# A change to a kernel

A Trainium2 kernel in raw Bass. Each change is traced through the code before it is run; then its result is given, and at the end why.

## The inputs

From the reference program:

~~~python
kernel_name = 'mk_recurrent_d2_jaxref_r8_b607f4'
~~~

The reference program's inputs, by name, type and shape:

~~~text
L0_attn_x: float32 [8, 512, 128]
L0_attn_w_qkv: float32 [128, 384]
L0_attn_b_qkv: float32 [384]
L0_attn_w_proj: float32 [128, 128]
L0_attn_b_proj: float32 [128]
L0_ffn_router_w: float32 [128, 8]
L0_ffn_w1: float32 [8, 128, 352]
L0_ffn_v1: float32 [8, 128, 352]
L0_ffn_w2: float32 [8, 352, 128]
L0_ffn_bias: float32 [128]
L1_attn_Wq: float32 [128, 128]
L1_attn_Wk: float32 [128, 128]
L1_attn_Wv: float32 [128, 128]
L1_attn_Wc: float32 [128, 128]
L1_attn_Ltri: float32 [16, 8, 8]
L1_ffn_Wr: float32 [128, 8]
L1_ffn_br: float32 [8]
L1_ffn_Wi: float32 [8, 128, 512]
L1_ffn_bi: float32 [8, 512]
L1_ffn_Wg: float32 [8, 128, 512]
L1_ffn_bg: float32 [8, 512]
L1_ffn_Wo: float32 [8, 512, 128]
L1_ffn_bo: float32 [8, 128]
L1_ffn_gamma: float32 [8, 128]
L1_ffn_beta: float32 [8, 128]
~~~

## The kernel

This version passes the check below. Parts that the changes do not touch are left out, as marked.

~~~python
from contextlib import ExitStack
import concourse.bass as bass
from concourse import mybir
F32 = mybir.dt.float32
F32R = mybir.dt.float32r
BF16 = mybir.dt.bfloat16
I32 = mybir.dt.int32
U32 = mybir.dt.uint32
ALU = mybir.AluOpType
ACT = mybir.ActivationFunctionType
AX = mybir.AxisListType.X
P = 128
EXPERTS = 8
SEQS = 8
SEQ = 512
QT = SEQ // P
TOK_TILES = SEQS * QT
# ... lines 18 to 25 stand in the diff
def build(nc, x, w_qkv, b_qkv, w_proj, b_proj, router_w, w1, v1, w2, ffn_bias,
          Wq, Wk, Wv, Wc, Ltri, Wr, br, Wi, bi, Wg, bg, Wo, bo, gamma, beta, out):
    D = x.shape[2]
    F0 = w1.shape[2]
    F1 = Wi.shape[2]
    SCALE = float(HD) ** -0.5
    CH = [[(0, 128), (128, 128), (256, F0 - 256)], [(c * 128, 128) for c in range(F1 // 128)]]
    DX = D + 2
    slots_x = [nc.dram_tensor(f"slots_x{L}", [TILES * TILE, DX], F32, kind="Internal").ap() for L in range(2)]
    TOKENS, TOKEN_ROW = SEQS * SEQ, TILES * TILE
# ... lines 36 to 38 left out
    q_halves = nc.dram_tensor("q_halves", [SEQS, HEADS, 32, SEQ], F32, kind="Internal").ap()
    k_halves = nc.dram_tensor("k_halves", [SEQS, HEADS, 32, SEQ], F32, kind="Internal").ap()
    ctx = ExitStack()
    with ctx:
        def sb(name, shape, dt=F32):
            return ctx.enter_context(nc.sbuf_tensor(name, shape, dt))
        def sem(name):
            return ctx.enter_context(nc.semaphore(name))
        ps = ctx.enter_context(nc.psum_tensor("ps", [P, 8, 512], F32))
        xres = sb("xres", [P, TOK_TILES, D])
        xn = sb("xn", [P, TOK_TILES, DX])
        attn = sb("attn", [P, TOK_TILES, D])
        xT_hi = sb("xT_hi", [P, SEQS, SEQ], F32R)
        xT_lo = sb("xT_lo", [P, SEQS, SEQ], F32R)
        ident = sb("ident", [P, P])
        before = sb("before", [P, P], BF16)
        ones_b = sb("ones_b", [P, 1], BF16)
        before64 = sb("before64", [CHOICES, CHOICES])
        ones64 = sb("ones64", [CHOICES, P])
# ... lines 58 to 64 stand in the diff
        one_row = sb("one_row", [1, P])
        cols = sb("cols", [P, 3])
        kmask = sb("kmask", [P, 4])
        krows = sb("krows", [P, 1])
        bproj_bc = sb("bproj_bc", [P, D])
        fbias_bc = sb("fbias_bc", [P, D])
        br_bc = sb("br_bc", [P, EXPERTS])
        bqkv_row = sb("bqkv_row", [1, 3 * D])
# ... lines 73 to 97 left out
        top = sb("top", [P, TOK_TILES, 2])
        pick = sb("pick", [P, TOK_TILES, EXPERTS])
        kmax = sb("kmax", [P, TOK_TILES])
        lmax = sb("lmax", [P, TOK_TILES])
        hot = sb("hot", [P, TOK_TILES, 2, EXPERTS])
        hot_b = sb("hot_b", [P, TOK_TILES, 2, EXPERTS], BF16)
        wsel = sb("wsel", [P, TOK_TILES, 2])
# ... lines 105 to 110 stand in the diff
        posw = sb("posw", [P, CHOICES, EXPERTS])
        posf = sb("posf", [P, CHOICES])
        pos = sb("pos", [P, CHOICES], U32)
        ecmp = sb("ecmp", [1, TILES, EXPERTS - 1])
        eidf = sb("eidf", [1, TILES])
        eid = sb("eid", [1, TILES], I32)
        tree = sb("tree", [P, CHOICES, 6])
        rden = sb("rden", [P, QT, 4])
# ... lines 119 to 133 stand in the diff
            def take(*shape, dt=F32):
                count[0] += 1
                return space.enter_context(nc.sbuf_tensor(f"stage{len(stages)}_{count[0]}", [P, *shape], dt)
                                           )[tuple([slice(None)] * (1 + len(shape)))]
            stages.append(space)
            return take, lambda *shape: take(*shape, dt=F32R)
        stages = []
        take, take_r = stage()
        NZ = TILES * TILE // P
        SLOT_PARTS = [(a, min(a + 12, NZ)) for a in range(0, NZ, 12)]
        N_SLOT = 16 * len(SLOT_PARTS)
        LOADS_AT, LOADS = 12 * SEQ, 8 * F1 + 14 * D + 8 * DX
        zeros = take(NZ, DX)
        stages[-1].close()
        take, take_r = stage()
        probs = take(2, 4, SEQ)
        vT = take(SEQ)
        o_sb = take(SEQ)
        onorm = take(QT, D)
        onT = take(SEQ)
        raw = take(2, F1)
        raw_halves = take_r(2, 2, F1)
        take(NZ * DX - 18 * SEQ)
        Hi = take_r(2, SEQ)
        Lo = take_r(2, SEQ)
        vaug = take(2, QT, HEADS, 32)
        Ks = take_r(GROUPS, SEQ)
        Qs = take_r(GROUPS, SEQ)
        stages[-1].close()
        take, take_r = stage()
        stages[-1].close()
        take, take_r = stage()
        xs = take_r(4, 2, P)
        qkv = take(4, 3, D)
        qT = take(4, P)
        state = take(8, D)
        y1 = take(4, D)
        y1T = take(2, P)
        take(LOADS_AT + LOADS - 38 * P)
        kv = take(4, HEADS, HD, HD)
        qkv_sum = take(HEADS, HD, HD)
        stages[-1].close()
        take, take_r = stage()
        gT_hi = take_r(2, TILE)
        gT_lo = take_r(2, TILE)
# ... lines 179 to 192 stand in the diff
        yg = take(4, 2, QT, D)
        zg = take(2, QT, D)
        sg = take(2, QT, D)
        stages[-1].close()
        ld_x = [sem(f"ld_x{n}") for n in range(3)]
        ld_a = sem("ld_a")
        ld_b = sem("ld_b")
# ... lines 200 to 219 left out
        gT_mm, ghi_set, glo_set = two("gT_mm"), two("ghi_set"), two("glo_set")
        gate_mm, up_mm, act_set = two("gate_mm"), two("up_mm"), two("act_set")
        h_set, down_mm, y_read = two("h_set"), two("down_mm"), two("y_read")
        xb_set, y_set = sem("xb_set"), (None, sem("y_set1"))
        est_chain, evar_set, erstd_set, xhat_set = (
            sem("est_chain"), sem("evar_set"), sem("erstd_set"), sem("xhat_set"))
        rows_go = sem("rows_go")
        shift_set = sem("shift_set")
        y_stored = [[sem(f"y_stored{L}{r}") for r in range(2)] for L in range(2)]
        gathered = [sem(f"gathered{n}") for n in range(4)]
        z_ready, silu_set, x_set = two("z_ready"), two("silu_set"), two("x_set")
        rows_weighted, gated_set = sem("rows_weighted"), sem("gated_set")
# ... lines 232 to 248 left out
        sum_mm, weigh_set, y1_set, y1T_mm, y1T_set, out1_mm, attn1_set = (
            sem("sum_mm"), sem("weigh_set"), sem("y1_set"), sem("y1T_mm"), sem("y1T_set"),
            sem("out1_mm"), sem("attn1_set"))
        def spread(ap, axis, shape):
            return ap.unsqueeze(axis).to_broadcast(shape)
# ... lines 254 to 257 left out
        def split3(pe, out_ap, w_hi_ap, w_lo_ap, x_hi_ap, x_lo_ap, start=True, stop=True):
            pe.matmul(out_ap, w_hi_ap, x_hi_ap, start=start, stop=False)
            pe.matmul(out_ap, w_hi_ap, x_lo_ap, start=False, stop=False)
            return pe.matmul(out_ap, w_lo_ap, x_hi_ap, start=False, stop=stop)
# ... lines 262 to 280 left out
        def load_output(eng, b, n):
            at = TOKEN_ROW + n * TOKENS + b * SEQ
            eng.dma_start(yg[:, b % 4, n, :, :], token_y[at:at + SEQ, :].rearrange("(t p) d -> p t d", p=P)
# ... lines 284 to 286 left out
        def outer_product(eng, s):
            four = [P, HEADS, HD, HD]
            by_head = qkv[:, s % 4, :, :].rearrange("p n (h r) -> p n h r", r=HD)
            return eng.tensor_tensor(kv[:, s % 4, :, :, :], spread(by_head[:, 1, :, :], 2, four),
                                     spread(by_head[:, 2, :, :], 3, four), ALU.mult)
# ... lines 292 to 311 left out
        def _(sp):
# ... lines 313 to 372 left out
            def expert_loads(L, first=False):
# ... lines 374 to 378 left out
                def load_up(i, r, e=None):
                    e = expert_of(i) if e is None else e
                    sp.dma_start(wu[:, r, :, 0:2 * F].bitcast(F32),
                                 halves_w[L][bass.ds(e, 1), :, :, :].rearrange("a p h n -> (a p) h n")
                                 ).then_inc(up_in[L][r], 16)
                def load_x(i, r, e=None):
                    sp.dma_start(xg[:, r, :, :].rearrange("p k d -> p (k d)"),
                                 slots_x[L][bass.ds(i * TILE, TILE), :].rearrange("(p k) d -> p (k d)", p=P)
# ... lines 387 to 389 left out
                def load_bo(r, e):
                    sp.dma_start(bo_row[:, r, :], bo[bass.ds(e, 1), :].to_broadcast([P, D])).then_inc(xg_in[1][r], 16)
                def load_down(i, r, e=None):
                    e = expert_of(i) if e is None else e
                    wd = down[bass.ds(e, 1), :, :].rearrange("a f n -> (a f) n")
                    if L == 0:
                        sp.dma_start(wdn[:, r, 0:2, :],
                                     wd[0:2 * P, :].rearrange("(c p) n -> p c n", p=P)).then_inc(dn_in[L][r], 16)
                        sp.dma_start(wdn[0:F - 2 * P, r, 2, :], wd[2 * P:F, :]).then_inc(dn_in[L][r], 16)
                    else:
                        sp.dma_start(wdn[:, r, :, :],
# ... lines 401 to 426 left out
                def refill(i, r, down=True):
# ... lines 428 to 434 left out
                    if L == 1:
                        sp.wait_ge(xb_set, i + 1)
# ... lines 437 to 445 left out
                    refill(k * 2, 0)
                    refill(k * 2 + 1, 1)
                refill(TILES - 3, 0)
                sp.wait_ge(down_mm[L], (TILES - 2) * nch)
                load_down(TILES - 1, 0)
                if L == 1:
                    sp.wait_ge(y_set[1], TILES - 2)
# ... lines 453 to 459 stand in the diff
                    load_output(sp, b, 0)
            def store_out(b):
                sp.wait_ge(x_set[1], b + 1)
                sp.dma_start(out[b, :, :].rearrange("(t p) d -> p t d", p=P),
                             xres[:, QT * b:QT * (b + 1), :]).then_inc(stored, 16)
            expert_loads(0, first=True)
            expert_loads(0)
# ... lines 467 to 487 left out
        def _(pool):
# ... lines 489 to 497 left out
            fill(half[:, :], -0.5)
# ... lines 499 to 501 left out
            def keep(ap, pattern, base, mult, op=ALU.is_ge, fill_with=0.0):
                pool.affine_select(out=ap, in_=ap, compare_op=op, fill=fill_with, base=base,
                                   pattern=pattern, channel_multiplier=mult).then_inc(pool_con, 1)
            keep(ident[:, :], [[-1, P]], 0, 1, ALU.not_equal, 1.0)
            keep(before[:, :], [[1, P]], -1, -1)
            keep(before64[:, :], [[1, CHOICES]], -1, -1)
            keep(causal[:, :], [[1, P]], 0, -1)
# ... lines 509 to 515 stand in the diff
            keep(kmask[:, :], [[-32, 4]], -24, 1)
            pool.wait_ge(pool_con, 19)
            keep(kmask[:, :], [[32, 4]], 25, -1)
            def clear(n):
                a, b = SLOT_PARTS[n]
                pool.memset(zeros[:, a:b, :], 0.0).then_inc(zero_set, 1)
            clear(0)
            def empty_slots():
                pool.wait_ge(halves_out, 96)
                pool.wait_ge(zero_set, len(SLOT_PARTS))
                pool.iota(zeros[:, :, D:D + 1], [[1, NZ], [0, 1]], base=0, channel_multiplier=NZ,
# ... lines 527 to 531 left out
            def copy_slots():
                for n, (a, b) in enumerate(SLOT_PARTS):
                    pool.wait_ge(slots_zero, N_SLOT + 16 * n)
                    pool.dma_start(slots_x[1].rearrange("(p a) d -> p (a d)", p=P)[:, a * DX:b * DX],
                                   slots_x[0].rearrange("(p a) d -> p (a d)", p=P)[:, a * DX:b * DX]
                                   ).then_inc(slots_zero, 16)
            links = [26]
            def link(ins):
                ins.then_inc(pool_con, 1)
                links[0] += 1
                pool.wait_ge(pool_con, links[0])
            def routing():
# ... lines 544 to 546 left out
                pool.tensor_tensor(carry[:, :, :], spread(before64[:, :], 2, C3), spread(tot[:, :], 1, C3),
                                   ALU.mult).then_inc(carry_set[0], 1)
                pool.wait_ge(hot_set[0], 2)
                link(pool.tensor_tensor(posw[:, :, :], posw[:, :, :], spread(off[:, :], 1, W3), ALU.add))
                link(pool.tensor_tensor(posw[:, :, :], posw[:, :, :],
                                        hot[:, :, :, :].rearrange("p t k e -> p (t k) e"), ALU.mult))
                link(pool.tensor_tensor(tree[:, :, 0:4], posw[:, :, 0:4], posw[:, :, 4:8], ALU.add))
                link(pool.tensor_tensor(tree[:, :, 4:6], tree[:, :, 0:2], tree[:, :, 2:4], ALU.add))
                link(pool.tensor_tensor(posf[:, :], tree[:, :, 4], tree[:, :, 5], ALU.add))
# ... lines 556 to 558 left out
            def diagonal_weights():
                pool.wait_ge(ld_b, 16 * N_B)
                pool.tensor_copy(ldiag[:, :, :], spread(ltri[:, :], 1, [P, HEADS, HD])).then_inc(pool_con, 1)
# ... lines 562 to 598 left out
            def token_root(L, b):
                t = slice(b * QT, (b + 1) * QT)
                pool.wait_ge(veps_set[L], b + 1)
                pool.tensor_tensor(rstd[:, t], veps[:, t], half[:, t], ALU.pow).then_inc(rstd_set[L], 1)
# ... lines 603 to 606 left out
            def norm_and_scatter(L):
# ... lines 608 to 613 left out
                for n in range(2):
# ... lines 615 to 617 left out
                    pool.iota(xn[:, :, D:D + 1], [[P, TOK_TILES], [0, 1]], base=TOKEN_ROW + n * TOKENS, channel_multiplier=1,
                              allow_small_or_imprecise_dtypes=True).then_inc(row_set, 1)
                    pool.wait_ge(pos_set[L], 1)
                    pool.tensor_copy(xn[:, :, D + 1:DX], wsel[:, :, n:n + 1]).then_inc(row_set, 1)
# ... lines 622 to 631 left out
                            piece = n * (TOK_TILES // 2) + t // 2
                            if piece >= 5:
                                pool.wait_ge(onorm_set, piece - 4)
                            split_piece(piece)
            def experts(L):
                def add_bias(i, r, k):
                    pool.wait_ge(xg_in[L][r], (k + 1) * 32)
# ... lines 639 to 662 stand in the diff
                            out=token_y, out_offset=bass.IndirectOffsetOnAxis(ap=ids_now[:, r, q:q + 1], axis=0),
                            in_=ysb[:, r, q, :], in_offset=None).then_inc(y_stored[L][r], 16)
                if L == 0:
                    def rows(i, r):
                        rows_of_tile(i, r)
                        scatter(i, r)
                    rows(0, 0)
                    for i in (2, 3):
                        rows(i - 1, 1 - i % 2)
                    for k in range(2, TILES // 2):
                        for r in range(2):
                            rows(k * 2 + r - 1, 1 - r)
# ... lines 675 to 681 stand in the diff
                    add_bias(i, r, k)
                    rows = not (isinstance(i, int) and i < 2)
                    if rows:
                        rows_of_tile(i - 2, r)
# ... lines 686 to 692 stand in the diff
                for k in range(2, TILES // 2):
                    for r in range(2):
                        tile(k * 2 + r, r, k)
                tile(TILES - 1, 0, TILES // 2)
                rows_of_tile(TILES - 2, 1)
# ... lines 698 to 705 stand in the diff
                if b + 1 < len(SLOT_PARTS):
                    clear(b + 1)
            diagonal_weights()
            empty_slots()
            pool.memset(vaug[:, :, :, :, HD:HD + 1], 1.0).then_inc(vaug_const, 1)
            routing()
            norm_and_scatter(0)
# ... lines 713 to 721 left out
        def _(pe):
# ... lines 723 to 781 left out
            def totals(L, bank):
                pe.wait_ge(hot_set[L], 1)
                for e in range(EXPERTS):
                    mm = pe.matmul(ps[0:CHOICES, bank, e:e + 1],
# ... lines 786 to 788 left out
            def positions(L, bank, col, pbank):
                pe.wait_ge(carry_set[L], 2 - L)
                pe.matmul(ps[:, bank, col:col + EXPERTS], ones64[:, :], tot[:, :], start=True, stop=True)
# ... lines 792 to 797 left out
            def attend(u, g, b, now):
                v, g2 = u + 2, (g + 2) % GROUPS
                for t in range(4):
# ... lines 801 to 862 left out
                    if t == 2:
# ... lines 864 to 872 left out
                        if g == 3 and now.load:
# ... lines 874 to 878 left out
                            split3(pe, ps[:, 6, :], wq_hi[:, 2, :], wq_lo[:, 2, :], seq_of(xT_hi, b + 1),
# ... lines 880 to 898 left out
            def project(which, b, bank):
                split3(pe, ps[:, bank, :], wq_hi[:, which, :], wq_lo[:, which, :],
# ... lines 901 to 906 left out
                mm.then_inc(pv_mm, 1)
            def experts(L):
                F = (F0, F1)[L]
                nch = len(CH[L])
                last = nch - 1
                def turn(i, r, k):
                    pe.wait_ge(xg_in[L][r], (k + 1) * (16, 32)[L])
# ... lines 914 to 920 stand in the diff
                    n, par = i * nch + f, (r * nch + f) % 2
                    at, M = CH[L][f]
                    if f == 0:
                        pe.wait_ge(ghi_set[L], i + 1)
                        pe.wait_ge(glo_set[L], i + 1)
                        pe.wait_ge(up_in[L][r], (k + 1) * 16)
                    for bank, col, done, free in ((1, 0, gate_mm, act_set), (2, F, up_mm, (h_set, act_set)[L])):
# ... lines 928 to 934 stand in the diff
                    M = CH[L][f][1]
                    pe.wait_ge(h_set[L], n + 1)
                    if f == 0:
# ... lines 938 to 946 stand in the diff
                    for f in range(nch):
                        if f < last:
                            up(i, r, f + 1, k, fresh=fresh and r == 0 and f + 1 < 2)
                        elif more:
                            up(i + 1, 1 - r, 0, k + r)
                        if f == 0 and more:
                            turn(i + 1, 1 - r, k + r)
# ... lines 954 to 962 left out
            def chunk(m, s, k, now):
                if now(3):
# ... lines 965 to 969 left out
                    bank = ps[:, 4, 0:3 * D]
                    pe.matmul(bank, xs[:, r, 0, :], w[0], start=True, stop=False)
                    pe.matmul(bank, xs[:, r, 0, :], w[1], start=False, stop=False)
                    pe.matmul(bank, xs[:, r, 1, :], w[0], start=False, stop=True).then_inc(qkv_mm, 1)
# ... lines 974 to 1029 left out
        def _(act):
            ident_f, copy_f = ACT.Identity, ACT.Copy
            def high_tokens(L, b):
                act.wait_ge(tp_done[L], b + 1)
                act.activation(xT_hi[:, b, :], ps[:, turned_bank(L, b), :], copy_f).then_inc(xhi_set[L], 1)
# ... lines 1035 to 1037 left out
            def high_half(b, o, bank):
# ... lines 1039 to 1041 left out
                act.activation(Hi[:, 1 - o, :], ps[:, bank, :], ident_f, bias=cols[:, 1 - o:2 - o]).then_inc(hi_set, 1)
            def attend(u, g, b, now):
                for t in range(4):
                    for j in range(4):
                        i = t * 4 + j
                        if now.main:
# ... lines 1048 to 1050 left out
                            act.activation(probs[:, t % 2, j, :], ps[:, 2 + bank_of(i), :], ACT.Exp,
                                           scale=SCALE).then_inc(exp_set, 1)
                        if isinstance(u, int) and u == -1 and (t, j) == (0, 3):
                            act.wait_ge(tot_mm[0], 1)
                            act.activation(tot[:, :], ps[0:CHOICES, 2, 0:EXPERTS], copy_f).then_inc(carry_set[0], 1)
                        if isinstance(u, int) and u == -1 and (t, j) == (1, 3):
                            act.wait_ge(pos_mm[0], 1)
                            act.activation(off[:, :], ps[:, 3, 0:EXPERTS], copy_f)
                            act.activation(posw[:, :, :].rearrange("p c e -> p (c e)"), ps[:, 4, :], copy_f
                                           ).then_inc(e_set[0], 1)
                        if (t, j) == (0, 3) and now.tail:
                            act.wait_ge(pv_mm, u * 4)
                            act.activation(o_sb, ps[:, 5, :], copy_f).then_inc(o_read, 1)
                        if (t, j) == (0, 3) and now.low:
# ... lines 1065 to 1067 left out
                            act.activation(m_hi[:, (g + 1) % 2, :], ps[0:16, 6, 0:P], copy_f).then_inc(mhi_set, 1)
# ... lines 1069 to 1073 left out
                        if (t, j) == (2, 3) and g == 0 and now.tail:
                            act.wait_ge(onT_mm, b)
                            act.activation(onT, ps[:, 6, :], copy_f).then_inc(onT_set, 1)
                        if (t, j) == (3, 3) and now.next:
                            high_half(b + 2, 1, 6)
                        if (t, j) == (3, 3) and g == 3 and now.load:
                            act.wait_ge(vtp_mm, b + 2)
                            act.activation(vaug[:, now.load_even, :, :, 0:HD],
                                           ps[:, 6, :].rearrange("p (t h r) -> p t h r", t=QT, r=HD),
                                           copy_f).then_inc(vaug_set, 1)
            def experts(L):
# ... lines 1085 to 1091 stand in the diff
                        if L == 1 and f == 0:
                            act.wait_ge(dn_in[L][r], (k + 1) * 16 * NDN[L])
                        if not (first and r == 0 and f < 2):
# ... lines 1095 to 1113 stand in the diff
                        act.activation(ysb[:, r, q, :], ysb[:, r, q, :], copy_f, scale=wnow[:, r, q:q + 1]
                                       ).then_inc(rows_weighted, 1)
                high_rows(0, 0)
                tile(0, 0, 0, first=True)
                tile(1, 1, 0, first=True)
                for k in range(1, TILES // 2):
                    tile(k * 2, 0, k)
# ... lines 1121 to 1127 stand in the diff
                    if now(-1):
                        act.wait_ge(weigh_set, m)
                    act.activation(qkv[:, (s + 3) % 4, :, :].rearrange("p n d -> p (n d)"),
                                   ps[:, 4, 0:3 * D], copy_f).then_inc(qkv_set, 1)
                if now(-3):
                    b, c = chunk_of(s - 3, k)
                    t = b * QT + c
                    act.wait_ge(out1_mm, m - 2)
                    act.activation(attn[:, t, :] if isinstance(t, int) else
                                   attn[:, bass.ds(t, 1), :].rearrange("p a d -> p (a d)"),
                                   ps[:, 5, P:2 * P], copy_f).then_inc(attn1_set, 1)
                if now(1):
# ... lines 1140 to 1142 left out
                    act.activation(qT[:, (s + 1) % 4, :], ps[:, 5, 0:P], copy_f).then_inc(qT_set, 1)
                if now(-2):
# ... lines 1145 to 1147 left out
                    act.activation(y1T[:, s % 2, :], ps[:, 6, 0:P], copy_f).then_inc(y1T_set, 1)
            def normed(L, b):
                act.wait_ge(shift_set, L * SEQS + b + 1)
                if L == 1:
                    act.wait_ge(scattered[0], 16 * CHOICES)
                for t in range(b * QT, (b + 1) * QT):
                    ins = act.activation(xn[:, t, 0:D], xres[:, t, :], ident_f, scale=rstd[:, t:t + 1],
                                         bias=shift[:, t:t + 1])
# ... lines 1156 to 1162 stand in the diff
                r = b % 2
                act.wait_ge(z_ready[L], b + 1)
                if b + 4 < SEQS:
                    load_output(act, b + 4, 1)
                if b >= 2:
                    act.wait_ge(x_set[L], b - 1)
                act.activation(sg[:, r, :, :], zg[:, r, :, :], ACT.Silu).then_inc(silu_set[L], 1)
            for b in range(SEQS + 1):
# ... lines 1171 to 1174 left out
                if b < GROUPS:
                    act.activation(Ks[:, b, :], krows[:, :].to_broadcast([P, SEQ]), copy_f).then_inc(ks_const, 1)
# ... lines 1177 to 1188 left out
            act.activation(rden[:, 0, 0:1], half[:, 0:1], ACT.Silu)
# ... lines 1190 to 1204 left out
            act.activation(rden[:, 0, 0:1], half[:, 0:1], ACT.Silu)
# ... lines 1206 to 1208 left out
        def _(dve):
            links = [0]
            def link(ins):
                ins.then_inc(dve_chain, 1)
                links[0] += 1
                dve.wait_ge(dve_chain, links[0])
# ... lines 1215 to 1240 left out
            def statistics(L, b):
# ... lines 1242 to 1249 left out
                dve.tensor_scalar(veps[:, t], mv[:, t, 1], EPS_LN, None, ALU.add).then_inc(veps_set[L], 1)
# ... lines 1251 to 1261 left out
            def sums(L):
                dve.wait_ge(logit_mm[L], SEQS)
                dve.wait_ge(pool_con, 19)
                link(dve.tensor_reduce(logits[:, :, :], ps[:, 2, :].rearrange("p (t n e) -> p t e n", n=2, e=EXPERTS),
                                       AX, ALU.add))
                if L == 1:
                    link(dve.tensor_tensor(logits[:, :, :], logits[:, :, :], spread(br_bc[:, :], 1, S3), ALU.add))
                link(dve.tensor_reduce(lmax[:, :], logits[:, :, :], AX, ALU.max))
                dve.tensor_tensor(logits[:, :, :], logits[:, :, :], spread(lmax[:, :], 2, S3),
                                  ALU.subtract).then_inc(z_set[L], 1)
            def first_candidates(L):
                dve.wait_ge(z_set[L], 1)
                link(dve.scalar_tensor_tensor(pick[:, :, :], logits[:, :, :], 0.0, spread(key8[:, :], 1, S3),
                                              ALU.is_ge, ALU.mult))
            def second_candidates():
                link(dve.tensor_reduce(top[:, :, 1], elog[:, :, :], AX, ALU.max))
                link(dve.tensor_tensor(pick[:, :, :], elog[:, :, :], spread(top[:, :, 1], 2, S3), ALU.is_ge))
                link(dve.tensor_tensor(pick[:, :, :], pick[:, :, :], spread(key8[:, :], 1, S3), ALU.mult))
            def choice(k):
                link(dve.tensor_reduce(kmax[:, :], pick[:, :, :], AX, ALU.max))
                link(dve.tensor_tensor(hot[:, :, k, :], pick[:, :, :], spread(kmax[:, :], 2, S3), ALU.is_equal))
            def first_out(L):
                dve.wait_ge(e_set[L], 1)
                if L == 0:
                    link(dve.tensor_reduce(esum[:, :], elog[:, :, :], AX, ALU.add))
                link(dve.scalar_tensor_tensor(elog[:, :, :], hot[:, :, 0, :], -2.0, elog[:, :, :], ALU.mult, ALU.add))
            def choice_weights(L):
                dve.tensor_copy(hot_b[:, :, :, :], hot[:, :, :, :]).then_inc(hot_set[L], 1)
                if L == 1:
                    link(dve.tensor_scalar(esum[:, :], top[:, :, 1], 1.0, None, ALU.add))
# ... lines 1292 to 1301 left out
            def choices_between(t, j):
# ... lines 1303 to 1307 left out
                if (t, j) == (1, 1):
                    first_out(0)
                if (t, j) == (1, 3):
                    second_candidates()
                if (t, j) == (2, 2):
                    choice(1)
                if (t, j) == (3, 1):
# ... lines 1315 to 1322 stand in the diff
            def tile_experts():
                N3 = [1, TILES, EXPERTS - 1]
                link(dve.tensor_tensor(ecmp[:, :, :], spread(first[0:1, 1:EXPERTS], 1, N3),
                                       spread(tile_no[:, :], 2, N3), ALU.is_le))
                return dve.tensor_reduce(eidf[:, :], ecmp[:, :, :], AX, ALU.add)
            def routing(L):
                choices(L)
# ... lines 1330 to 1332 left out
                dve.tensor_tensor(carry[:, :, :], spread(before64[:, :], 2, C3), spread(tot[:, :], 1, C3),
# ... lines 1334 to 1336 left out
                link(dve.tensor_copy(off[:, :], ps[:, 6, EXPERTS:2 * EXPERTS]))
                first_tiles()
                W3 = [P, CHOICES, EXPERTS]
                link(dve.tensor_tensor(posw[:, :, :], ps[:, 0, :].rearrange("p (c e) -> p c e", e=EXPERTS),
                                       spread(off[:, :], 1, W3), ALU.add))
                link(dve.tensor_tensor(posw[:, :, :], posw[:, :, :],
                                       hot[:, :, :, :].rearrange("p t k e -> p (t k) e"), ALU.mult))
                link(dve.tensor_reduce(posf[:, :], posw[:, :, :], AX, ALU.add))
# ... lines 1345 to 1349 left out
            def low_half(b, o, bank):
                dve.wait_ge(hi_set, b * 2 + (o + 1))
                dve.scalar_tensor_tensor(Lo[:, 1 - o, :], ps[:, bank, :], cols[:, 1 - o:2 - o],
                                         Hi[:, 1 - o, :].bitcast(F32), ALU.add, ALU.subtract).then_inc(lo_set, 1)
            def attend(u, g, b, now):
                gt, v = (g + 3) % GROUPS, u + 2
                for t in range(4):
                    for j in range(4):
                        i = t * 4 + j
                        if now.max:
                            dve.wait_ge(s_mm, v * 16 + (i + 1))
                            at = max_head(j) * 4 + t
                            dve.tensor_reduce(nmax[:, g % 2, at:at + 1], ps[:, (0, 1, 7)[bank_of(i)], :], AX, ALU.max,
# ... lines 1363 to 1381 left out
                        if (t, j) == (1, 3) and now.tail:
# ... lines 1383 to 1385 left out
                            dve.wait_ge(rden_set, u)
                            dve.tensor_tensor(onorm[:, :, 32 * gt:32 * gt + 32].rearrange("p q (j r) -> p q j r", j=4),
                                              turned[:, :, :, 0:HD], spread(rden[:, :, :], 3, [P, QT, 4, HD]),
                                              ALU.mult).then_inc(onorm_set, 1)
                        if (t, j) == (3, 3) and g == 0 and now.tail:
                            dve.wait_ge(out_mm, b)
                            dve.tensor_tensor(rows_of(attn, b - 1), ps[:, 6, :].rearrange("p (q d) -> p q d", q=QT),
# ... lines 1393 to 1398 stand in the diff
                    if not (isinstance(i, int) and i < 2):
                        dve.wait_ge(y_read[L], i - 1)
                    dve.tensor_copy(wrow[:, r, :], xg[:, r, :, D + 1])
# ... lines 1402 to 1450 stand in the diff
                def normalize(i, r, k):
                    y = res[:, r, :, :]
# ... lines 1453 to 1460 stand in the diff
                def tile(i, r, k, first=False, last=False):
                    for f in range(nch):
                        n, par, M = i * nch + f, (r * nch + f) % 2, CH[L][f][1]
                        dve.wait_ge(act_set[L], n + 1)
                        if not (first and r == 0 and f < 2):
# ... lines 1466 to 1472 stand in the diff
                                                     ALU.add, ALU.mult).then_inc(h_set[L], 1)
                        if L == 0 and f == 0 and not (first and r == 0):
                            weighted(i - 1, 1 - r, k - 1 + r)
                        if f == 1 and not last:
                            low_rows(i + 1, 1 - r)
                        if L == 1 and not (first and r == 0):
                            endings = ((residual,), (variance,), (center,), (normalize,))
                            if last:
# ... lines 1481 to 1489 left out
                tile(TILES - 1, 0, TILES // 2, last=True)
                if L == 0:
                    weighted(TILES - 1, 0, TILES // 2)
# ... lines 1493 to 1495 left out
            def chunk(m, s, k, now):
# ... lines 1497 to 1508 left out
                if now(0):
# ... lines 1510 to 1512 left out
                    bank = 2 * (s % 2)
                    sums = ps[:, bank:bank + 2, :].rearrange("p n (h e d) -> p (n h) e d", e=HD, d=HD)
                    q = qkv[:, s % 4, 0, :].rearrange("p (h d) -> p h d", d=HD)
                    dve.tensor_tensor(qkv_sum, sums, spread(q, 2, [P, HEADS, HD, HD]), ALU.mult
# ... lines 1517 to 1527 left out
                    dve.tensor_reduce(y1[:, s % 4, :].rearrange("p (h e) -> p h e", e=HD), qkv_sum, AX, ALU.add
                                      ).then_inc(y1_set, 1)
            def combine(L):
                def weigh(b):
# ... lines 1532 to 1535 left out
                    dve.tensor_tensor(zg[:, r, :, :], yg[:, b % 4, 0, :, :], yg[:, b % 4, 1, :, :], ALU.add
# ... lines 1537 to 1545 left out
                def add(b):
# ... lines 1547 to 1549 left out
                    ins = dve.tensor_tensor(rows_of(xres, b), rows_of(xres, b), sg[:, r, :, :], ALU.add)
                    ins.then_inc(x_set[L], 1)
                if L == 1:
                    for b in range(SEQS + 2):
                        if b < SEQS:
                            weigh(b)
                        if b >= 2:
                            add(b - 2)
# ... lines 1558 to 1560 left out
                for b in range(SEQS + 3):
# ... lines 1562 to 1565 left out
                    if 1 <= b < SEQS + 1:
                        if b == 1:
                            product(0)
                        add(b - 1)
# ... lines 1570 to 1575 left out
            dve.tensor_reduce(krows[:, :], kmask[:, :], AX, ALU.add).then_inc(setup_ev, 1)
# ... lines 1577 to 1622 left out
~~~

## The check

Each version is built for the chip and then run in the instruction-level simulator with its race detector on. The run must end, and the outputs must be finite and agree with the reference within bounds. A version can fail by a data race, a semaphore race, a deadlock, NaN or inf, wrong values, a read of memory that it has not written, or a refusal by the build. The simulator fills memory that was never written with NaN and refuses most reads of bytes that still belong to an earlier tile.

## Change 1, to the kernel above

~~~diff
--- before.py
+++ after.py
@@ -18,8 +18,10 @@
 HEADS = 16
 HD = 8
 GROUPS = 4
-TILE = 512
-TILES = 23
+TILE = 384
+TILES = 29
+KT = TILE // P
+FULL = -(-SEQS * SEQ // TILE)
 CHOICES = 2 * TOK_TILES
 EPS_LN = 1e-5
 EPS_EXPERT = 1e-12
@@ -58,7 +60,7 @@
         causal = sb("causal", [P, P])
         head_block = sb("head_block", [P, HEADS, HD])
         key8 = sb("key8", [P, EXPERTS])
-        thr = sb("thr", [P, EXPERTS])
+        thr = sb("thr", [P, FULL])
         before8 = sb("before8", [P, EXPERTS, EXPERTS])
         tile_no = sb("tile_no", [1, TILES])
         half = sb("half", [P, TOK_TILES])
@@ -105,6 +107,7 @@
         tot = sb("tot", [CHOICES, EXPERTS])
         carry = sb("carry", [CHOICES, CHOICES, EXPERTS])
         cmp8 = sb("cmp8", [P, EXPERTS, EXPERTS])
+        over = sb("over", [P, EXPERTS, FULL])
         ntile = sb("ntile", [P, EXPERTS])
         first = sb("first", [P, EXPERTS])
         off = sb("off", [P, EXPERTS])
@@ -119,15 +122,15 @@
         nmax = sb("nmax", [P, 2, 16])
         m_hi = sb("m_hi", [16, 2, P], F32R)
         m_lo = sb("m_lo", [16, 2, P], F32R)
-        ids = sb("ids", [P, TILES, 4], U32)
-        ids_now = sb("ids_now", [P, 2, 4], U32)
-        wrow = sb("wrow", [P, 2, 4])
-        wnow = sb("wnow", [P, 2, 4])
+        ids = sb("ids", [P, TILES, KT], U32)
+        ids_now = sb("ids_now", [P, 2, KT], U32)
+        wrow = sb("wrow", [P, 2, KT])
+        wnow = sb("wnow", [P, 2, KT])
         ebcol = sb("ebcol", [P, 2, 8])
-        estats = sb("estats", [P, 4, 6])
-        eagg = sb("eagg", [P, 5, 4])
-        emean = sb("emean", [P, 4])
-        everstd = sb("everstd", [P, 2, 4])
+        estats = sb("estats", [P, KT, 6])
+        eagg = sb("eagg", [P, 5, KT])
+        emean = sb("emean", [P, KT])
+        everstd = sb("everstd", [P, 2, KT])
         def stage():
             space = ExitStack()
             count = [0]
@@ -179,14 +182,15 @@
         gact = take(2, TILE)
         gsig = take(2, TILE)
         hT = take(2, TILE)
-        xb = take(2, 4, D)
+        xb = take(2, KT, D)
+        take(6144 - 10 * TILE - 2 * KT * D)
         wu = take_r(2, 2, 2 * F1)
         wdn = take(2, 4, D)
-        xg = take(2, 4, DX)
+        xg = take(2, KT, DX)
         bo_row = take(2, D)
         vecs = take(2, 2, D)
-        ysb = take(2, 4, D)
-        res = take(2, 4, D)
+        ysb = take(2, KT, D)
+        res = take(2, KT, D)
         stages[-1].close()
         take, take_r = stage()
         take(LOADS_AT)
@@ -453,7 +457,7 @@
                     load_vecs(TILES - 1, 0)
             def load_outputs(L):
                 for r in range(2):
-                    sp.wait_ge(y_stored[L][r], 64 * ((TILES + 1 - r) // 2))
+                    sp.wait_ge(y_stored[L][r], 16 * KT * ((TILES + 1 - r) // 2))
                 for b in range(SEQS):
                     if b >= 4:
                         sp.wait_ge(z_ready[L], b - 3)
@@ -509,7 +513,7 @@
             keep(before8[:, :, :], [[1, EXPERTS], [-1, EXPERTS]], -1, 0)
             pool.iota(key8[:, :], [[-1, EXPERTS]], base=EXPERTS, channel_multiplier=0,
                       allow_small_or_imprecise_dtypes=True).then_inc(pool_con, 1)
-            pool.iota(thr[:, :], [[TILE, EXPERTS]], base=0, channel_multiplier=0,
+            pool.iota(thr[:, :], [[TILE, FULL]], base=0, channel_multiplier=0,
                       allow_small_or_imprecise_dtypes=True).then_inc(pool_con, 1)
             pool.iota(tile_no[:, :], [[1, TILES]], base=0, channel_multiplier=0,
                       allow_small_or_imprecise_dtypes=True).then_inc(pool_con, 1)
@@ -639,24 +643,24 @@
                     if not (isinstance(i, int) and i < 2):
                         pool.wait_ge(y_read[L], i - 1)
                     pool.tensor_tensor(xb[:, r, :, :], xg[:, r, :, 0:D],
-                                       spread(bo_row[:, r, :], 1, [P, 4, D]), ALU.add).then_inc(xb_set, 1)
+                                       spread(bo_row[:, r, :], 1, [P, KT, D]), ALU.add).then_inc(xb_set, 1)
                 def root(i, r):
                     pool.wait_ge(evar_set, i + 1)
-                    pool.tensor_tensor(everstd[:, r, :], everstd[:, r, :], half[:, 0:4], ALU.pow
+                    pool.tensor_tensor(everstd[:, r, :], everstd[:, r, :], half[:, 0:KT], ALU.pow
                                        ).then_inc(erstd_set, 1)
                 def rows_of_tile(i, r):
                     pool.wait_ge(ids_set[L], i + 1)
                     if not (isinstance(i, int) and i < 2):
-                        pool.wait_ge(y_stored[L][r], (i - r) * 32)
+                        pool.wait_ge(y_stored[L][r], (i - r) * (8 * KT))
                     pool.tensor_copy(ids_now[:, r, :], ids[:, i, :] if isinstance(i, int) else
                                      ids[:, bass.ds(i, 1), :].rearrange("p a q -> p (a q)")).then_inc(ids_now_set[L], 1)
-                def scatter(i, r, part=range(4)):
+                def scatter(i, r, part=range(KT)):
                     if 0 in part:
                         pool.wait_ge(ids_now_set[L], i + 1)
                     if L == 0:
                         pool.wait_ge(y_read[0], i + 1)
                     else:
-                        pool.wait_ge(rows_weighted, i * 4 + (part[-1] + 1))
+                        pool.wait_ge(rows_weighted, i * KT + (part[-1] + 1))
                     pool.sem_inc(rows_go, 1)
                     for q in part:
                         pool.indirect_dma_start(
@@ -675,7 +679,7 @@
                     rows_of_tile(TILES - 2, 1)
                     scatter(TILES - 2, 1, range(2))
                     rows_of_tile(TILES - 1, 0)
-                    scatter(TILES - 2, 1, range(2, 4))
+                    scatter(TILES - 2, 1, range(2, KT))
                     scatter(TILES - 1, 0)
                     return
                 def tile(i, r, k):
@@ -686,7 +690,7 @@
                         scatter(i - 2, r, range(2))
                     root(i - 1, 1 - r)
                     if rows:
-                        scatter(i - 2, r, range(2, 4))
+                        scatter(i - 2, r, range(2, KT))
                 add_bias(0, 0, 0)
                 for i in range(1, 4):
                     tile(i, i % 2, i // 2)
@@ -698,8 +702,8 @@
                 scatter(TILES - 2, 1, range(2))
                 rows_of_tile(TILES - 1, 0)
                 root(TILES - 1, 0)
-                scatter(TILES - 2, 1, range(2, 4))
-                for q in range(4):
+                scatter(TILES - 2, 1, range(2, KT))
+                for q in range(KT):
                     scatter(TILES - 1, 0, (q,))
             for b in range(SEQS):
                 token_root(0, b)
@@ -914,7 +918,7 @@
                     if not (isinstance(i, int) and i == 0):
                         pe.wait_ge(ghi_set[L], i)
                         pe.wait_ge(glo_set[L], i)
-                    for q in range(4):
+                    for q in range(KT):
                         mm = pe.transpose(ps[:, 0, q * P:(q + 1) * P], xg[:, r, q, 0:D], ident[:, :])
                     mm.then_inc(gT_mm[L], 1)
                 def up(i, r, f, k, fresh=False):
@@ -928,7 +932,7 @@
                         if not fresh:
                             pe.wait_ge(free[L], n - 1)
                         c = slice(col + at, col + at + M)
-                        split3(pe, ps[0:M, bank + 2 * par, :], wu[:, r, 0, c], wu[:, r, 1, c],
+                        split3(pe, ps[0:M, bank + 2 * par, 0:TILE], wu[:, r, 0, c], wu[:, r, 1, c],
                                gT_hi[:, r, :], gT_lo[:, r, :]).then_inc(done[L], 1)
                 def down(i, r, f, k, fresh=False):
                     n, par = i * nch + f, (r * nch + f) % 2
@@ -938,9 +942,9 @@
                         pe.wait_ge(dn_in[L][r], (k + 1) * 16 * NDN[L])
                         if not fresh:
                             pe.wait_ge(y_read[L], i - 1)
-                    for q in range(4):
+                    for q in range(KT):
                         mm = pe.matmul(ps[:, 5 + r, q * P:(q + 1) * P], hT[0:M, par, q * P:(q + 1) * P],
-                                       wdn[0:M, r, f, :], start=(f == 0 and q == 0), stop=(f == last and q == 3),
+                                       wdn[0:M, r, f, :], start=(f == 0 and q == 0), stop=(f == last and q == KT - 1),
                                        skip_group_check=True)
                     mm.then_inc(down_mm[L], 1)
                 def tile(i, r, k, fresh=False, more=True):
@@ -1085,7 +1089,7 @@
                 nch = len(CH[L])
                 def high_rows(i, r):
                     act.wait_ge(gT_mm[L], i + 1)
-                    act.activation(gT_hi[:, r, :], ps[:, 0, :], copy_f).then_inc(ghi_set[L], 1)
+                    act.activation(gT_hi[:, r, :], ps[:, 0, 0:TILE], copy_f).then_inc(ghi_set[L], 1)
                 def tile(i, r, k, first=False, last=False):
                     for f in range(nch):
                         n, par, M = i * nch + f, (r * nch + f) % 2, CH[L][f][1]
@@ -1095,19 +1099,19 @@
                             act.wait_ge(h_set[L], n - 1)
                         act.wait_ge(gate_mm[L], n + 1)
                         if L == 0:
-                            act.activation(gact[0:M, par, :], ps[0:M, 1 + 2 * par, :], ACT.Gelu).then_inc(act_set[L], 1)
+                            act.activation(gact[0:M, par, :], ps[0:M, 1 + 2 * par, 0:TILE], ACT.Gelu).then_inc(act_set[L], 1)
                         else:
-                            act.activation(gact[:, par, :], ps[:, 1 + 2 * par, :], ACT.Gelu,
+                            act.activation(gact[:, par, :], ps[:, 1 + 2 * par, 0:TILE], ACT.Gelu,
                                            bias=ebcol[:, r, f:f + 1])
                             act.wait_ge(up_mm[L], n + 1)
-                            act.activation(gsig[:, par, :], ps[:, 2 + 2 * par, :], ACT.Tanh, scale=0.5,
+                            act.activation(gsig[:, par, :], ps[:, 2 + 2 * par, 0:TILE], ACT.Tanh, scale=0.5,
                                            bias=ebcol[:, r, 4 + f:5 + f]).then_inc(act_set[L], 1)
                         if f == 1 and not last:
                             high_rows(i + 1, 1 - r)
                         if L == 1 and f < 2 and not first:
-                            weighted(i - 2, r, (2 * f, 2 * f + 1))
+                            weighted(i - 2, r, range(2 * f, min(2 * f + 2, KT)))
                         if L == 1 and last and f == 3:
-                            weighted(i - 1, 1 - r, range(4))
+                            weighted(i - 1, 1 - r, range(KT))
                 def weighted(i, r, part):
                     act.wait_ge(y_set[1], i + 1)
                     for q in part:
@@ -1121,7 +1125,7 @@
                     tile(k * 2 + 1, 1, k)
                 tile(TILES - 1, 0, TILES // 2, last=True)
                 if L == 1:
-                    weighted(TILES - 1, 0, range(4))
+                    weighted(TILES - 1, 0, range(KT))
             def chunk(m, s, k, now):
                 if now(3):
                     act.wait_ge(qkv_mm, m + 4)
@@ -1156,7 +1160,7 @@
                 ins.then_inc(xn_set[L], 1)
             def first_outputs(L):
                 for r in range(2):
-                    act.wait_ge(y_stored[L][r], 64 * ((TILES + 1 - r) // 2))
+                    act.wait_ge(y_stored[L][r], 16 * KT * ((TILES + 1 - r) // 2))
                 for b in range(4):
                     load_output(act, b, 1)
             def gate(L, b):
@@ -1315,8 +1319,9 @@
                     choice_weights(0)
             def first_tiles():
                 E3 = [P, EXPERTS, EXPERTS]
-                link(dve.tensor_tensor(cmp8[:, :, :], spread(off[:, :], 2, E3), spread(thr[:, :], 1, E3), ALU.is_gt))
-                link(dve.tensor_reduce(ntile[:, :], cmp8[:, :, :], AX, ALU.add))
+                O3 = [P, EXPERTS, FULL]
+                link(dve.tensor_tensor(over[:, :, :], spread(off[:, :], 2, O3), spread(thr[:, :], 1, O3), ALU.is_gt))
+                link(dve.tensor_reduce(ntile[:, :], over[:, :, :], AX, ALU.add))
                 link(dve.tensor_tensor(cmp8[:, :, :], before8[:, :, :], spread(ntile[:, :], 1, E3), ALU.mult))
                 link(dve.tensor_reduce(first[:, :], cmp8[:, :, :], AX, ALU.add))
                 link(dve.tensor_scalar(off[:, :], first[:, :], float(TILE), None, ALU.mult))
@@ -1393,6 +1398,7 @@
                                               spread(bproj_bc[:, :], 1, [P, QT, D]), ALU.add).then_inc(attn_set, 1)
             def experts(L):
                 nch = len(CH[L])
+                CHAIN = KT + 6
                 def low_rows(i, r):
                     dve.wait_ge(gT_mm[L], i + 1)
                     dve.wait_ge(ghi_set[L], i + 1)
@@ -1402,49 +1408,49 @@
                     dve.tensor_copy(ids[:, i, :] if isinstance(i, int) else
                                     ids[:, bass.ds(i, 1), :].rearrange("p a q -> p (a q)"),
                                     xg[:, r, :, D]).then_inc(ids_set[L], 1)
-                    dve.tensor_tensor(gT_lo[:, r, :], ps[:, 0, :], gT_hi[:, r, :].bitcast(F32),
+                    dve.tensor_tensor(gT_lo[:, r, :], ps[:, 0, 0:TILE], gT_hi[:, r, :].bitcast(F32),
                                       ALU.subtract).then_inc(glo_set[L], 1)
                 def weighted(i, r, k):
                     dve.wait_ge(down_mm[L], (i + 1) * nch)
                     dve.wait_ge(ids_set[L], i + 1)
                     if not (isinstance(i, int) and i < 2):
-                        dve.wait_ge(y_stored[L][r], (i - r) * 32)
-                    for q in range(4):
+                        dve.wait_ge(y_stored[L][r], (i - r) * (8 * KT))
+                    for q in range(KT):
                         ins = dve.scalar_tensor_tensor(ysb[:, r, q, :], ps[:, 5 + r, q * P:(q + 1) * P],
                                                        wrow[:, r, q:q + 1], fbias_bc[:, :], ALU.mult, ALU.add)
                     ins.then_inc(y_read[L], 1)
                 def residual(i, r, k):
                     dve.wait_ge(ids_set[1], i + 1)
                     if not (isinstance(i, int) and i < 2):
-                        dve.wait_ge(rows_weighted, (i - 1) * 4)
+                        dve.wait_ge(rows_weighted, (i - 1) * KT)
                     dve.tensor_copy(wnow[:, r, :], wrow[:, r, :])
                     dve.wait_ge(down_mm[L], (i + 1) * nch)
                     dve.wait_ge(xb_set, i + 1)
-                    dve.scalar_tensor_tensor(res[:, r, :, :].rearrange("p q d -> p (q d)"), ps[:, 5 + r, :], 0.5,
+                    dve.scalar_tensor_tensor(res[:, r, :, :].rearrange("p q d -> p (q d)"), ps[:, 5 + r, 0:TILE], 0.5,
                                              xb[:, r, :, :].rearrange("p q d -> p (q d)"), ALU.mult, ALU.add
                                              ).then_inc(y_read[L], 1)
                     dve.wait_ge(y_read[L], i + 1)
-                    for q in range(4):
+                    for q in range(KT):
                         dve.bn_stats(estats[:, q, :], res[:, r, q, :]).then_inc(est_chain, 1)
                 def variance(i, r, k):
                     even, odd = estats[:, :, 0:3], estats[:, :, 3:6]
-                    dve.wait_ge(est_chain, i * 10 + 4)
+                    dve.wait_ge(est_chain, i * CHAIN + KT)
                     dve.tensor_tensor(eagg[:, 0, :], even[:, :, 1], odd[:, :, 1], ALU.add).then_inc(est_chain, 1)
                     dve.tensor_tensor(eagg[:, 1, :], even[:, :, 1], odd[:, :, 1], ALU.subtract).then_inc(est_chain, 1)
                     dve.tensor_tensor(eagg[:, 2, :], even[:, :, 2], odd[:, :, 2], ALU.add).then_inc(est_chain, 1)
-                    dve.wait_ge(est_chain, i * 10 + 7)
+                    dve.wait_ge(est_chain, i * CHAIN + KT + 3)
                     dve.tensor_scalar(emean[:, :], eagg[:, 0, :], 0.5, None, ALU.mult).then_inc(est_chain, 1)
                     dve.tensor_tensor(eagg[:, 3, :], eagg[:, 1, :], eagg[:, 1, :], ALU.mult).then_inc(est_chain, 1)
                     dve.tensor_scalar(eagg[:, 4, :], eagg[:, 2, :], 1.0 / D, EPS_EXPERT, ALU.mult, ALU.add
                                       ).then_inc(est_chain, 1)
-                    dve.wait_ge(est_chain, i * 10 + 10)
+                    dve.wait_ge(est_chain, i * CHAIN + KT + 6)
                     dve.scalar_tensor_tensor(everstd[:, r, :], eagg[:, 3, :], 0.25, eagg[:, 4, :],
                                              ALU.mult, ALU.add).then_inc(evar_set, 1)
                 def center(i, r, k):
                     y = res[:, r, :, :]
                     dve.wait_ge(vec_in[r], (k + 1) * 32)
-                    dve.wait_ge(est_chain, i * 10 + 10)
-                    for q in range(4):
+                    dve.wait_ge(est_chain, i * CHAIN + KT + 6)
+                    for q in range(KT):
                         ins = dve.scalar_tensor_tensor(y[:, q, :], y[:, q, :], emean[:, q:q + 1], vecs[:, r, 0, :],
                                                        ALU.subtract, ALU.mult)
                     ins.then_inc(xhat_set, 1)
@@ -1453,8 +1459,8 @@
                     dve.wait_ge(erstd_set, i + 1)
                     dve.wait_ge(xhat_set, i + 1)
                     if not (isinstance(i, int) and i < 2):
-                        dve.wait_ge(y_stored[L][r], (i - r) * 32)
-                    for q in range(4):
+                        dve.wait_ge(y_stored[L][r], (i - r) * (8 * KT))
+                    for q in range(KT):
                         ins = dve.scalar_tensor_tensor(ysb[:, r, q, :], y[:, q, :], everstd[:, r, q:q + 1], vecs[:, r, 1, :],
                                                        ALU.mult, ALU.add)
                     ins.then_inc(y_set[L], 1)
@@ -1466,7 +1472,7 @@
                             dve.wait_ge(down_mm[L], n - 1)
                         if L == 0:
                             dve.wait_ge(up_mm[L], n + 1)
-                            dve.tensor_tensor(hT[0:M, par, :], ps[0:M, 2 + 2 * par, :], gact[0:M, par, :],
+                            dve.tensor_tensor(hT[0:M, par, :], ps[0:M, 2 + 2 * par, 0:TILE], gact[0:M, par, :],
                                               ALU.mult).then_inc(h_set[L], 1)
                         else:
                             dve.scalar_tensor_tensor(hT[:, par, :], gsig[:, par, :], 1.0, gact[:, par, :],
~~~

### Trace

1. Hunks in order.
- Constants: TILE 384, TILES 29, KT = 3, FULL.
- `thr` becomes [P, FULL] and `over` is new.
- `ids`, `ids_now`, `wrow`, `wnow`, `estats`, `eagg`, `emean`, `everstd` take KT.
- Expert stage: `xb`, `xg`, `ysb`, `res` take KT, and a pad is added before `wu`.
- SP: `y_stored` totals.
- Pool: iota of `thr`, `add_bias`, `root`, `rows_of_tile`, `scatter` and the tail.
- PE: transposes, `split3` width, `down`.
- ACT: widths, `weighted` parts, `first_outputs`.
- DVE: `first_tiles`, `low_rows`, `weighted`, `residual`, `variance` (CHAIN), `center`, `normalize`, `hT`.

2. Are 29 tiles enough? There are 8192 choices over 8 experts. The sum of ceil(c/384) is at most (8192 + 8*383)/384 = 29.3, so 29. `FULL = -(-SEQS * SEQ // TILE)` parses as -((-4096)//384) = 11. An expert receives at most 4096 tokens. The thresholds run 0, 384, ..., 3840, and counting `off > thr` gives exactly the ceiling up to 11. Eight thresholds would have stopped at 3072, and that is what `over` avoids. The new count is right.

3. `first_tiles` operands: `over` is [P,8,11], `off` is spread on axis 2 and `thr` on axis 1, all SBUF on DVE. `link` waits before the reduce reads `over`. `cmp8` is then fully written by the multiply before its own reduce. `thr` is filled by the Pool iota with `[[TILE, FULL]]` under the same `pool_con` increment, so the count of 19 is unchanged; `sums` has `dve.wait_ge(pool_con, 19)`. Nothing is read unwritten.

4. Slots: NZ = 29*384/128 = 87. SLOT_PARTS is range(0,87,12): eight parts, the last (84,87). There were eight before, so N_SLOT and the `clear(b + 1)` calls keep their counts. 11136 rows divide as 128*87. `load_x` uses `(p k) d` with p = P over 384 rows, so k = 3, matching `xg[:, r]` of 3*130.

5. Loop parity: 29 is odd, as 23 was. `range(2, TILES // 2)` is k = 2..13, tiles 4..27, then tile 28 with r = 0. In the L = 0 Pool path, `rows(k * 2 + r - 1, 1 - r)` ends at 26, and the tail does 27 and 28. `refill(TILES - 3, 0)` is tile 26, still even. These close.

6. `y_stored`: three scatters of 16 give 48 per tile. Tile i waits for (i-r)/2 earlier tiles: 48*(i-r)/2 = 24*(i-r), and the code has `(i - r) * (8 * KT)`. For i = 2 that is 48; for i = 28, 672. Totals are 48*15 = 720 for r = 0 and 48*14 for r = 1, as `16 * KT * ((TILES + 1 - r) // 2)` says. All agree.

7. `rows_weighted`: ACT does range(0,2) at f = 0 and range(2, min(4,3)) = {2} at f = 1. Pool waits i*3+2, then i*3+3. `residual` waits (i-1)*3, which is every row through tile i-2. At the end, tile 28 does 26 in f = 0,1 and 27 at f = 3, and 28 afterwards. Pool's last loop waits 85, 86, 87, and the total is 87. `rows_go` gets one increment fewer in that tail. No waiter on it is printed.

8. `est_chain`: 3 bn_stats, 3 sums, 3 scalars, so CHAIN = 9. The waits are 9i+3, 9i+6, 9i+9. For i = 28 the last is 261 = 29*9. It closes.

9. PSUM: transposes write 0:384 of bank 0, and both readers take `0:TILE`. Gate and up write 0:384, and their readers also take `0:TILE`. `down` writes q = 0..2 with start only at f = 0, q = 0. By the Trainium skill's PSUM page that clears the bank's bits, so q = 1, 2 overwrite at f = 0 and add from f = 1. Stop is at q = 2. `residual` reads `0:TILE`. No unwritten column is read, and bank ownership is as before.

10. Stage layout, in words, with F1 = 512 (four chunks). Attention: 4096 + 4*512 + 1024 + 2048 = 9216 = 18*SEQ. The pad of 87*130 - 9216 = 2094 is positive, and `Hi` starts at 11312, just after `zeros`. Experts: 10*384 + 768 = 4608, the pad is 1536, and `wu` starts at 6144 = LOADS_AT. `wu` ends at 10240 and `wdn` at 11264, below `Hi`, so weight prefetch during attention touches no Hi. The largest stage falls by about 650 words, more than the additions to fixed buffers (`over` is 352 bytes). Space is no issue.

11. What moved against what? `xg` is 11264..12044, `bo_row` 12048..12304, `vecs` to 12816, `ysb` to 13584, `res` to 14352. `kv` starts at 13072, past all loads, so mixer-time prefetch stays inside its reserve.
- `xg[:,0]` (to 11654) now meets `Hi` from 11312; before, only `xg[:,1]` did. The scattered slots must precede `load_x`, and late pieces wait `onorm_set, piece - 4`, up to 27 of 32. `high_half(b + 2, 1, 6)` for the last sequence comes at b = 5, well before that. The exact gate before `load_x` is left out.
- `sg` is 11264..12288 and now meets `bo_row`; before, `bo_row` began at 12304. In layer 1, `sg` is written only after z_ready, hence after all `y_stored`, which follow `xb_set`. That order holds. In layer 0's combine, a `bo_row` prefetch for layer 1 would have to follow `add`, which reads `sg`. The wait before those loads is left out. Prefetched `wu` and `wdn` already overlap `yg` and `zg`, so some wait on combine must exist, but whether it is `x_set[0]` is not shown.

12. Leftover fours: `ebcol` 8 and `4 + f` are chunk indices, f = 0..3, not rows. `half[:, 0:KT]` is in range. `ids`, `eid`, `ecmp` and `tile_no` follow TILES. `load_output` uses QT = 4 tokens, independent of TILE. Padding ids are slot numbers below TOKEN_ROW = 11136, distinct from token rows.

13. Weighing: every printed count, width and bound agrees with the new tile. The riskiest new access is the moved `bo_row` over `sg`, with `xg[:,0]` over `Hi` second; if an unseen gate is too early, a data race follows. For layer 1's combine it is closed by the `y_stored` wait in `first_outputs`; for layer 0 the deciding line is unseen. The forecast is a pass.

Verdict before the run: it passes the check (chance of passing: 66 in 100).

### Result

The version failed with a data race.

~~~text
RaceCondition: Single-core race (core 0)
WRITE(stage5_6) without proper synchronization with prior op READ(stage4_5) which is PE instruction #3299, but this WRITE is only synchronized with PE instructions through #3251.
Prior Instruction I-10912 :  PE Matmult wait:S[y1_set]>=29 out=[dt.float32@ps_set+3072:[[4096, 128], [1, 128]]] in=[dt.float32@ident_set:[[128, 128], [1, 128]], dt.float32@stage4_5_set:[[512, 128], [1, 128]]] start_tensor_calc=False stop_tensor_calc=True tile_size=(128, 128) tile_position=(0, 0)  update:S[y1T_mm]++1
Current Instruction I-4558 :  PL TensorTensor wait:S[xg_in10]>=32 out=[dt.float32@stage5_6_set:[[768, 128], [1, 384]]] in=[dt.float32@stage5_10_set:[[780, 128], [130, 3], [1, 128]], dt.float32@stage5_11_set:[[256, 128], [0, 3], [1, 128]]] op=AluOpType.add  update:S[xb_set]++1
~~~

## Trying a fix

`stage4_5` is the mixer's `y1`, words 4096..4608 of the stage space; `stage5_6` is `xb`. With TILE 384 the five buffers before `xb` end at 10*384 = 3840, so `xb` takes 3840..4608, over the end of `state` and all of `y1`. At TILE 512 it began at 5120, past `y1T`'s end at 4864. Pool's `add_bias(0, 0, 0)` waits on `xg_in10` for its loads, likely prefetched during the mixer, so nothing orders it behind the read of `y1` by PE instruction #3299; Pool is synchronized with PE only through #3251. The change put its pad after `xb`. A repair can return `xb` to words the mixer leaves free. Moving the pad ahead of it does that; a wait would delay Pool instead. The other four buffers there have writers behind `gT_mm`.

~~~diff
--- before.py
+++ after.py
@@ -183,6 +183,6 @@
         gsig = take(2, TILE)
         hT = take(2, TILE)
+        take(6144 - 10 * TILE - 2 * KT * D)
         xb = take(2, KT, D)
-        take(6144 - 10 * TILE - 2 * KT * D)
         wu = take_r(2, 2, 2 * F1)
         wdn = take(2, 4, D)
~~~

The pad of 1536 words now fills 3840..5376 and `xb` takes 5376..6144, clear of the mixer's working buffers, which end at 4864. `wu` still starts at 6144, so no later offset and no space total moves. `hT` stays over `state`, but its writer waits on `act_set`, behind the first transposes that PE issues after the mixer. What remains is a fault later in the layer 1 experts, such as a left-out count that still assumes four rows; a pass is more likely. Chance of passing: 80 in 100.

The patched version passed the check.

The pass confirms the cause: with `xb` at 5376..6144 the race is gone, though the patched version was not run on a chip. The patch cures the fault; it adds no wait and gives up no part of the change, since the pad keeps its size. "The other four buffers" is a miscount: five precede `xb`, all with writers behind `gT_mm`. The mixer's working buffers do not all end at 4864 either: `kv` and `qkv_sum` follow from word 13072, and `xb` is clear of them too. That the loads are prefetched during the mixer was a guess at left-out lines. No run tested the `bo_row` and `sg` order alone.

## Why change 1 failed

The deciding rule is the Trainium skill's: engines run in parallel unless a semaphore orders them. For its first two tiles `add_bias` waits only on `xg_in[L][r]`, whose loads stay inside the reserve above `LOADS_AT` and so need not follow the mixer. Before the change, only disjoint words protected this write: `xb` lay in the gap between the mixer's 38 * P words and the reserve. A chip could corrupt `y1` too (not run).

The trace in hindsight. Step 10 went wrong. It computed "10*384 + 768 = 4608, the pad is 1536", which is right, but drew from it only where `wu` and `wdn` lie. It never set the new `xb` range against the mixer's 38 * P = 4864 words, although `take(LOADS_AT + LOADS - 38 * P)` prints that sum.

Step 11 asked "What moved against what?" but began its list at `xg`. It took prefetch staying "inside its reserve" as enough, though a compute write that waits only on those loads can land outside it. The printed wait in `add_bias` and the order of the `take` calls showed this.

Step 13 then named `bo_row` over `sg` as the riskiest access, which was the wrong place. The patched version leaves `xg`, `bo_row`, `Hi` and `sg` where they were and passes, so no run shows a fault in either suspicion. The counts in steps 2 to 8 hold on recount.

To carry over. When a tile-size constant shrinks buffers in stages that alias the same SBUF words, recompute every buffer's start. Compare each one whose first writer no wait orders after the earlier stage's last accesses with the words that stage still uses. A writer that waits only on prefetched loads is one such case.
